# A change to a kernel

A Trainium2 kernel in raw Bass. Each change is traced through the code before it is run; then its result is given, and at the end why.

## The inputs

From the reference program:

~~~python
kernel_name = 'mk_conv_preact_d2_conv_nhwc128_1a83eb'
~~~

The reference program's inputs, by name, type and shape:

~~~text
x: float32 [4, 32, 128, 128]
L0_conv_norm1_w: float32 [1]
L0_conv_norm1_b: float32 [1]
L0_conv_Kcw: float32 [1, 32, 32, 17, 2]
L0_conv_Ksw: float32 [32, 1]
L0_conv_Qcw: float32 [1, 32, 32, 17, 2]
L0_conv_Qsw: float32 [32, 1]
L0_conv_Vcw: float32 [1, 32, 32, 17, 2]
L0_conv_Vsw: float32 [32, 1]
L0_conv_Pcw: float32 [32, 1, 64, 33, 2]
L0_conv_Psw: float32 [1, 32]
L0_conv_attn_w: float32 [1]
L0_conv_attn_b: float32 [1]
L0_conv_norm2_w: float32 [1]
L0_conv_norm2_b: float32 [1]
L0_conv_m0cw: float32 [1, 1, 64, 33, 2]
L0_conv_m0sw: float32 [1, 1]
L0_conv_m1cw: float32 [1, 1, 64, 33, 2]
L0_conv_m1sw: float32 [1, 1]
L0_conv_mon_w: float32 [1]
L0_conv_mon_b: float32 [1]
L1_conv_weight_real: float32 [32, 32, 128, 65]
L1_conv_weight_imag: float32 [32, 32, 128, 65]
~~~

## The kernel

This version passes the check below. Parts that the changes do not touch are left out, as marked.

~~~python
import math
import numpy as np
import concourse.bass as bass
from concourse import mybir
from contextlib import ExitStack
F32 = mybir.dt.float32
ALU = mybir.AluOpType
ACT = mybir.ActivationFunctionType
AX = mybir.AxisListType
NB, NT, NHD = 4, 32, 32
HH = WW = 128
NI = NB * NT
NG = 32
KW, KH = 33, 64
M2 = KW * KH
KP = 64 + KW
ROOT2 = math.sqrt(2.0)
# ... lines 18 to 22 left out
GI = 8
NGRP = NI // GI
GPB = NT // GI
EPS = 1e-5
KWF = WW // 2 + 1
CB = 2
NBLK = (KW + 1) // CB
MB = CB * KH
PB = 4
NCK = NHD // PB
SL = 2
# ... lines 34 to 39 stand in the diff
    n = np.arange(128)
    k = np.concatenate([np.arange(32), np.arange(-32, 0)])
    j = np.arange(KW)
# ... lines 43 to 57 left out
    part = np.arange(128)[:, None]
    c["dsel"] = np.concatenate([part // PB == np.arange(NT)[None, :], part % PB == np.arange(PB)[None, :]], 1) * 1.0
    c["ones"] = np.ones((128, 128))
# ... lines 61 to 67 stand in the diff
            for o, ko in enumerate(rows_out):
                for s in (0, 1):
                    if ki == ko:
# ... lines 71 to 128 left out
class Chain:
    def __init__(self, eng, sem):
        self.eng, self.sem, self.n = eng, sem, 0
    def link(self, ins):
        self.n += 1
        ins.then_inc(self.sem, 1)
        self.eng.wait_ge(self.sem, self.n)
# ... lines 136 to 151 left out
def wait(eng, sem, value):
    if not (isinstance(value, int) and value <= 0):
        eng.wait_ge(sem, value)
# ... lines 155 to 161 left out
def build(nc, a, c, out):
# ... lines 163 to 176 left out
    os_ = dram("os_", (HH, 4, NT, NB * 32))
# ... lines 178 to 180 left out
    def sems(name, n):
        return [sem(f"{name}_{i}") for i in range(n)]
    def sem(name):
        assert name not in names
        names.add(name)
        h = nc.alloc_semaphore(name=name)
        if name not in POOL_TRANSFERS:
            held.append(h)
        return h
    with top:
        def keep(name, shape):
            return top.enter_context(nc.sbuf_tensor(name, shape, F32))
# ... lines 193 to 209 left out
        pa = keep("pa", [128, KW, 2, KH])
# ... lines 211 to 217 left out
        room = keep("room", [128, 4 * M2])
# ... lines 219 to 227 left out
        with ExitStack() as p1:
            def sb(name, shape):
                return p1.enter_context(nc.sbuf_tensor(name, shape, F32))
            def pb(name, shape):
                return p1.enter_context(nc.psum_tensor(name, shape, F32))
# ... lines 233 to 263 left out
            s_x = sems("image_rows_loaded", 2)
            s_xd = sems("row_group_loaded", GPB)
            s_w = sem("weights_loaded")
            s_f1 = sem("h_transform_done")
            s_e1 = sem("h_transform_copied")
            s_f2 = sem("w_transform_done")
            s_e2 = sem("w_transform_copied")
            s_xs = sems("spectrum_stored", 2)
# ... lines 272 to 278 left out
            s_col = sem("weight_columns_ready")
# ... lines 280 to 293 left out
            def _(sp):
# ... lines 295 to 297 left out
                def load(b):
                    for u in range(GPB):
                        wait(sp, s_f1, GPB * b + u + 1 - GPB)
                        sp.dma_start(xd[:, u, :].rearrange("h (g w) -> h g w", g=GI),
                                     x[bass.ds((b * GPB + u) * GI, GI)].rearrange("g h w -> h g w")).then_inc(s_xd[u], 16)
# ... lines 303 to 305 left out
                def spectra_back(b):
                    for q in s_xs:
                        sp.wait_ge(q, 16 * (GPB // 2) * (b + 1))
                    sp.dma_start(room[32 * b:32 * b + 32, 0:2 * M2], xs[32 * b:32 * b + 32].rearrange("i m k -> i (m k)")).then_inc(s_xt, 16)
# ... lines 310 to 316 left out
            def _(pool):
                def store(b):
                    for u in range(GPB):
                        g = GPB * b + u
                        pool.wait_ge(s_e2, g + 1)
                        pool.dma_start(xs[bass.ds(g * GI, GI)].rearrange("i m k -> m i k"),
                                       xst[:, u % 2]).then_inc(s_xs[u % 2], 16)
                per_batch(pool, store)
                for q in s_xs:
                    pool.wait_ge(q, 16 * NGRP // 2)
            @block.scalar
            def _(act):
                for n, t in kept:
                    act.dma_start(t[:, :], c[n]).then_inc(s_const, 16)
                for i, n in enumerate(SCALARS):
                    src = a["L0_conv_" + n]
                    act.dma_start(sc[:, i:i + 1], bass.AP(src.tensor, 0, [[0, 128], [1, 1]])).then_inc(s_const, 16)
                for t, n in ((symv, "symv"), (symr, "symr"), (cm, "cm")):
                    act.dma_start(t[:, :], c[n]).then_inc(s_w, 16)
                for i, n in enumerate(("Ksw", "Qsw", "Vsw", "Psw")):
                    src = a["L0_conv_" + n]
                    act.dma_start(hs[:, i:i + 1], bass.AP(src.tensor, 0, [[1, NHD], [1, 1]])).then_inc(s_w, 16)
                    if i < 2:
                        act.dma_start(rows[:, i, :], bass.AP(src.tensor, 0, [[0, 128], [1, NHD]])).then_inc(s_w, 16)
                for i, n in enumerate(("Kcw", "Qcw", "Vcw")):
                    act.dma_start(kvq[:, i, :], a["L0_conv_" + n].rearrange("a n h w r -> (a n) (h w r)")).then_inc(s_w, 16)
                for i, n in enumerate(("m0cw", "m1cw")):
                    act.dma_start(mst[:, i].rearrange("h w r -> h (w r)"), a["L0_conv_" + n].rearrange("a n h w r -> (a n h) (w r)")).then_inc(s_mst, 16)
                act.dma_start(praw, a["L0_conv_Pcw"].rearrange("n a h w r -> (n a) h w r")).then_inc(s_w, 16)
# ... lines 346 to 349 left out
                def copy_w(b, u):
# ... lines 351 to 353 left out
                    act.activation(xst[:, u % 2], f2[u % 2][:, :].rearrange("m (i k) -> m i k", i=GI),
                                   ACT.Copy).then_inc(s_e2, 1)
                xg = xa.rearrange("p (h g q) -> p g h q", g=NG, q=4)
                def normalise(n):
                    act.activation(xg[:, n], xg[:, n], ACT.Identity, scale=gs[:, 2, n:n + 1], bias=gs[:, 3, n:n + 1]).then_inc(s_xa, 1)
                act.wait_ge(s_rw, 1)
                def copy(b):
                    for u in range(GPB):
# ... lines 362 to 364 left out
                        act.activation(yb[:, u % 2], f1[u % 2][:, :].rearrange("w (i r k) -> w r i k", i=GI, r=2),
                                       ACT.Copy, scale=rt[:, 0, b:b + 1]).then_inc(s_dc, 1)
                        act.wait_ge(s_dc, g + 1)
                        act.activation(yb[:, u % 2, 0, :, 0:1], yb[:, u % 2, 0, :, 0:1],
                                       ACT.Identity, bias=rt[:, 1, b:b + 1]).then_inc(s_e1, 1)
# ... lines 370 to 380 left out
            def _(pe):
# ... lines 382 to 396 left out
                pe.wait_ge(s_col, 1)
# ... lines 398 to 436 left out
            def _(dve):
# ... lines 438 to 574 left out
        with ExitStack() as p2:
            def sb(name, shape):
                return p2.enter_context(nc.sbuf_tensor(name, shape, F32))
            def pb(name, shape):
                return p2.enter_context(nc.psum_tensor(name, shape, F32))
# ... lines 580 to 629 left out
            FRONT = 2
            BESIDE = [2 if j < KW - FRONT - NZ + 2 else 1 if j < NZ - 2 else 0 for j in range(NZ)]
            def beside(j):
                first = FRONT + sum(BESIDE[:j])
                return range(first, first + BESIDE[j])
            @block.sync
            def _(sp):
# ... lines 637 to 669 left out
            def _(pool):
# ... lines 671 to 693 left out
            def _(act):
# ... lines 695 to 736 left out
            def _(pe):
# ... lines 738 to 807 left out
            def _(dve):
# ... lines 809 to 863 left out
        with ExitStack() as p3:
            def sb(name, shape):
                return p3.enter_context(nc.sbuf_tensor(name, shape, F32))
            def pb(name, shape):
                return p3.enter_context(nc.psum_tensor(name, shape, F32))
# ... lines 869 to 872 left out
            sq = sb("sq", [128, 512])
# ... lines 874 to 887 left out
            def _(sp):
                for blk in range(2, NBLK):
                    wait(sp, s_qp, NPL * (blk - 1))
                    wait(sp, s_q, ND * (blk - 1))
                    load_block(sp, blk)
                    if blk == 2:
                        sp.wait_ge(s_qu, 1)
                        sp.dma_start(room[:, 0:2 * M2], xs.rearrange("i m k -> i (m k)")).then_inc(s_x4, 16)
                        sp.dma_start(room[:, 2 * M2:4 * M2], bass.AP(mpl.tensor, 0, [[0, 128], [1, 2 * M2]])).then_inc(s_m0, 16)
            @block.gpsimd
            def _(pool):
                for blk in range(NBLK):
                    m = width(blk)
                    pool.wait_ge(s_blk[blk % 2], 16 * (NB + 1) * (blk // 2 + 1))
                    for n in range(NPL):
                        t = NPL * blk + n
                        if t < 2:
                            continue
                        wait(pool, s_qpu, t - 1)
                        nc.gpsimd.tensor_tensor(q2[:, t % 2, :, :, 0:m], bc(weights(blk, n), 2, NB), spectra(blk), ALU.mult).then_inc(s_qp, 1)
            @block.scalar
            def _(act):
                act.wait_ge(s_am, 2)
                act.activation(at[:, :], skip, ACT.Copy).then_inc(s_at, 1)
                act.wait_ge(s_cb, 1)
                act.activation(v1("cbeta"), pm[1][:, 0:1], ACT.Copy).then_inc(s_cv, 1)
                act.wait_ge(s_cv, 1)
                for blk in range(NBLK):
                    u, m = blk % 2, width(blk)
                    for t in range(MIXB * blk, min(MIX3, MIXB * blk + MIXB)):
                        copy_mixed(act, t, pm, ms, sq, s_mm, s_mc, s_ms, s_sq, 0)
                    act.wait_ge(s_qpu, NPL * (blk + 1))
                    wait(act, s_ac, blk - 1)
                    act.activation(a0[:, u, 0:m], acc[u][:, 0:m], ACT.Copy).then_inc(s_a0, 1)
                for q in s_ms:
                    act.wait_ge(q, 16 * MIX3 // 2)
            @block.tensor
            def _(pe):
# ... lines 926 to 959 left out
            def _(dve):
# ... lines 961 to 964 left out
                def combine(blk):
                    u, m = blk % 2, width(blk)
                    dve.wait_ge(s_a0, blk + 1)
                    first = a0[:, u, 0:m].rearrange("p (w h) -> p w h", h=KH)
                    up, down = (acc[u][:, r * m:r * m + m].rearrange("p (w h) -> p w h", h=KH) for r in (1, 2))
                    dst = pa[:, CB * blk:CB * blk + m // KH]
# ... lines 971 to 991 left out
        cols = fac.enter_context(nc.sbuf_tensor("cols", [128, 2, 4, 2, NI], F32))
# ... lines 993 to 999 left out
        def product(ch, V, dst, src, t, lo, hi):
# ... lines 1001 to 1007 left out
            last = V.tensor_tensor(dst[:, lo:hi, 1], dst[:, lo:hi, 1], tr, ALU.add)
            if lo == 0:
                ch.link(last)
                last = V.memset(dst[:, 0, 0:2, 0:1], 0.0)
            return last
        def square_sum(act, done, n, junk, src, into, scale=1.0):
# ... lines 1014 to 1019 left out
        with ExitStack() as p4:
            def sb(name, shape):
                return p4.enter_context(nc.sbuf_tensor(name, shape, F32))
            def pb(name, shape):
                return p4.enter_context(nc.psum_tensor(name, shape, F32))
# ... lines 1025 to 1039 left out
            s_col = sem("mixed_column0_ready")
# ... lines 1041 to 1052 left out
            def _(sp):
                for u in range(GPB):
                    sp.dma_start(mg5[:, u], mixr[:, u * GI:u * GI + GI, :]).then_inc(s_mg5[u], 16)
            @block.gpsimd
            def _(pool):
                for h in dead:
                    pool.sem_clear(h)
            @block.tensor
            def _(pe):
# ... lines 1062 to 1099 left out
            def _(act):
# ... lines 1101 to 1161 left out
            def _(dve):
# ... lines 1163 to 1168 left out
                def residual(j):
                    lo, hi = kw_of(j)
                    first = max(lo, 1)
# ... lines 1172 to 1227 left out
                V.tensor_tensor(dcm[:, 0:1], e1, t, ALU.subtract).then_inc(s_dc, 1)
# ... lines 1229 to 1242 left out
        def inverse_h(pe, b, u, ts, pz, s_ts, s_s1, s_z):
            g = GPB * b + u
            pe.wait_ge(s_ts, g + 1)
# ... lines 1246 to 1257 left out
        yt = ahead.enter_context(nc.sbuf_tensor("yt6", [128, KW, 2, KH], F32))
        s_yt = sem("hidden_columns_loaded")
        s_qh, s_mg7 = sem("p7_matrix_loaded"), sems("p7_images_loaded", 2)
        with ExitStack() as p5:
            def sb(name, shape):
                return p5.enter_context(nc.sbuf_tensor(name, shape, F32))
            def pb(name, shape):
                return p5.enter_context(nc.psum_tensor(name, shape, F32))
# ... lines 1266 to 1269 left out
            sq = sb("sq5", [128, 2, GI, WW])
# ... lines 1271 to 1281 left out
            s_ts, s_s1, s_z, s_s2 = sem("p5_spectra_staged"), sem("p5_rows_done"), sem("p5_rows_copied_back"), sem("p5_pixels_done")
# ... lines 1283 to 1285 left out
            s_f1, s_e1, s_f2, s_e2, s_yo = sem("p5_h_transform_done"), sem("p5_h_transform_copied"), sem("p5_w_transform_done"), sem("p5_w_transform_copied"), sems("hidden_spectrum_stored", GPB)
# ... lines 1287 to 1291 left out
            def _(sp):
                sp.dma_start(ph[:, :], c["ph"]).then_inc(s_ph, 16)
                def load(b):
                    for u in range(GPB):
                        g = GPB * b + u
                        wait(sp, s_m5, g + 1 - GPB)
                        sp.dma_start(mg[:, u], mixr[:, bass.ds(g * GI, GI), :]).then_inc(s_mg[u], 16)
                def hidden_back(b):
                    for q in s_yo:
                        sp.wait_ge(q, 16 * (b + 1))
                    sp.dma_start(yt[32 * b:32 * b + 32].rearrange("p w r h -> p (w r h)"), ys[32 * b:32 * b + 32].rearrange("i m k -> i (m k)")).then_inc(s_yt, 16)
                load(1)
                sp.dma_start(room[:, 2 * M2:4 * M2], bass.AP(mpl.tensor, 2 * M2, [[0, 128], [1, 2 * M2]])).then_inc(s_m1, 16)
                load(2)
                hidden_back(0)
                load(3)
                for b in range(1, NB):
                    hidden_back(b)
            @block.gpsimd
            def _(pool):
                def stage(b, u):
                    g = GPB * b + u
                    wait(pool, s_s1, g - 1)
                    nc.gpsimd.tensor_copy(ts[:, u % 2], tt[:, :, bass.ds(g * GI, GI)]).then_inc(s_ts, 1)
                def store(b, u):
                    g = GPB * b + u
                    pool.wait_ge(s_e2, g + 1)
                    pool.dma_start(ys[bass.ds(g * GI, GI)].rearrange("i m k -> m i k"), yo[:, u]).then_inc(s_yo[u], 16)
                def body(b):
                    for u in range(GPB):
                        lagged(b, u, 0, stage)
                        lagged(b, u, 2, store)
                each_batch(body)
                store(NB - 1, GPB - 2)
                store(NB - 1, GPB - 1)
                for q in s_yo:
                    pool.wait_ge(q, 16 * NGRP // GPB)
            @block.tensor
            def _(pe):
                def forward_h(b, u):
                    g = GPB * b + u
                    pe.wait_ge(s_y, g + 1)
                    wait(pe, s_e1, g)
# ... lines 1335 to 1337 left out
                def forward_w(b, u):
                    g = GPB * b + u
                    pe.wait_ge(s_e1, g + 1)
# ... lines 1341 to 1354 left out
                pe.wait_ge(s_rd, NGRP)
                pe.wait_ge(s_sn, NGRP)
                nc.tensor.matmul(pq[:, 0:1], ysq[:, :], ones[:, 0:1], start=True, stop=True).then_inc(s_q5, 1)
            @block.scalar
            def _(act):
                def rows_back(b, u):
# ... lines 1361 to 1363 left out
                    act.activation(zs[0:KP, u % 2], pz[0:KP, :].rearrange("m (i h) -> m i h", i=GI), ACT.Copy).then_inc(s_z, 1)
                def forward_copy(b, u):
# ... lines 1366 to 1370 left out
                    act.activation(odd[:, u % 2], v[:, :, 33:65], ACT.Copy).then_inc(s_e1, 1)
                def sines_copy(b, u):
# ... lines 1373 to 1375 left out
                    act.activation(sines[:, u % 2], pq[0:2 * KW, 0:32 * GI].rearrange("m (i k) -> m i k", i=GI), ACT.Copy).then_inc(s_sn, 1)
                def gelu(b, u):
# ... lines 1378 to 1382 left out
                    act.activation(sq[:, u % 2], yall[:, g * GI:g * GI + GI, :], ACT.Square).then_inc(s_sqd, 1)
# ... lines 1384 to 1393 left out
            def _(dve):
                V = nc.vector
                V.memset(pz[32:64, :], 0.0).then_inc(s_pz, 1)
                def scale(b, u):
# ... lines 1398 to 1400 left out
                    V.tensor_tensor(pre[:, u % 2], mg[:, u], bc(c1b[:, bass.ds(g * GI, GI)], 2, WW), ALU.mult).then_inc(s_m5, 1)
# ... lines 1402 to 1406 left out
                def sum_squares(b, u):
                    g = GPB * b + u
                    dve.wait_ge(s_sqd, g + 1)
                    V.reduce_sum(ysq[:, bass.ds(g * GI, GI)], sq[:, u % 2], axis=AX.X).then_inc(s_rd, 1)
                def copy_out(b, u):
# ... lines 1412 to 1418 left out
                    V.tensor_tensor(yo[:, u, :, 63:31:-1], P[:, :, 1:33], Q, ALU.subtract).then_inc(s_e2, 1)
# ... lines 1420 to 1431 left out
        with ExitStack() as p6:
            def sb(name, shape):
                return p6.enter_context(nc.sbuf_tensor(name, shape, F32))
            def pb(name, shape):
                return p6.enter_context(nc.psum_tensor(name, shape, F32))
# ... lines 1437 to 1456 left out
            def _(sp):
                sp.dma_start(qh[:, :], c["qh"]).then_inc(s_qh, 16)
                for v, src in enumerate((mixd, x)):
                    sp.dma_start(pair0[:, v], src[0:GI].rearrange("i h w -> h i w")).then_inc(s_mg7[0], 16)
            @block.tensor
            def _(pe):
                pe.wait_ge(s_z, 1)
                nc.tensor.transpose(psy[:, 0:128], zp[:, 0].rearrange("p r h -> p (r h)"), ident[:, :]).then_inc(s_sa, 1)
                pe.wait_ge(s_cs, 1)
                nc.tensor.matmul(psy[:, 128:256], cs[:, :], sym[:, :], start=True, stop=True).then_inc(s_sc, 1)
                n = 0
                for q, chunks in enumerate(ROWS):
                    pe.wait_ge(s_zp, q + 1)
                    for j in chunks:
                        lo, hi = kw_of(j)
                        wait(pe, s_trc, n - 3)
                        for kw in range(lo, hi):
                            m = nc.tensor.transpose(ps[n % 4][:, 128 * (kw - lo):128 * (kw - lo) + 128], zp[:, kw].rearrange("p r h -> p (r h)"), ident[:, :])
                        m.then_inc(s_tr, 1)
                        n += 1
                pe.wait_ge(s_dg, 1)
                nc.tensor.matmul(pbc[:, 0:128], ones[:, :], dg[:, :], start=True, stop=True).then_inc(s_bc, 1)
            @block.scalar
            def _(act):
# ... lines 1481 to 1489 left out
                A.activation(pa[:, :, :, :], pa[:, :, :, :], ACT.Copy, scale=v1("g")).then_inc(s_pg, 1)
                product_energy(0, 1)
                act.wait_ge(s_sa, 1)
                A.activation(cs[:, :], psy[:, 0:128], ACT.Copy).then_inc(s_cs, 1)
# ... lines 1494 to 1501 left out
                for chunks in ROWS:
                    for j in chunks:
                        lo, hi = kw_of(j)
                        act.wait_ge(s_tr, n + 1)
                        A.activation(tt[:, lo:hi], ps[n % 4][:, 0:128 * (hi - lo)].rearrange("p (j i) -> p j i", i=NI), ACT.Copy).then_inc(s_trc, 1)
# ... lines 1507 to 1509 left out
            def _(dve):
# ... lines 1511 to 1515 left out
                for g, (lo, hi) in enumerate(COLS):
                    if g == 0:
                        dve.wait_ge(s_yt, 16 * NB)
                    last = product(ch, V, zp, yt, t6[:, g % 2], lo, hi)
                    last.then_inc(s_z, 1)
# ... lines 1521 to 1530 left out
                    first = max(lo, 1)
# ... lines 1532 to 1549 left out
                def rows_ready(q):
                    lo, hi = kw_of(ROWS[q][0])[0], kw_of(ROWS[q][-1])[1]
                    return V.scalar_tensor_tensor(zp[:, lo:hi], zp[:, lo:hi], r, pa[:, lo:hi], ALU.mult, ALU.add)
# ... lines 1553 to 1556 left out
                ch.link(V.tensor_tensor(mean, mean, t, ALU.subtract))
                ch.link(rows_ready(len(ROWS) - 1))
                V.tensor_tensor(zp[DC], zp[DC], mean, ALU.add).then_inc(s_zp, 1)
                V.tensor_scalar(dg[:, :], ident[:, :], c2, None, ALU.mult).then_inc(s_dg, 1)
                dve.wait_ge(s_bc, 1)
                ch.link(V.tensor_copy(c1b[:, :], pbc[:, 0:128]))
# ... lines 1563 to 1569 stand in the diff
                return p7.enter_context(nc.sbuf_tensor(name, shape, F32))
            def pb(name, shape):
                return p7.enter_context(nc.psum_tensor(name, shape, F32))
            pair1 = spare.rearrange("p (v i w) -> p v i w", v=2, i=GI)
# ... lines 1574 to 1576 left out
            pz = pb("pz7", [128, GI * 128])
            pi = pb("pi7", [128, GI * 128])
            pf = pb("pf7", [128, GI * 128])
            s_mg = s_mg7
            s_ts, s_s1, s_z, s_s2 = sem("p7_spectra_staged"), sem("p7_rows_done"), sem("p7_rows_copied_back"), sem("p7_pixels_done")
            s_m7 = sem("p7_mixed_and_input_joined")
            s_q7 = sem("p7_parts_added")
# ... lines 1584 to 1590 stand in the diff
            def _(sp):
                def load(b, u):
                    g = GPB * b + u
                    if g == 0:
                        return
                    wait(sp, s_q7, g - 1)
                    sp.dma_start(mg[u % 2], mixr[:, bass.ds(g * GI, GI), :]).then_inc(s_mg[u % 2], 16)
                    sp.dma_start(xg[u % 2], xr7[:, bass.ds(g * GI, GI), :]).then_inc(s_mg[u % 2], 16)
# ... lines 1599 to 1605 stand in the diff
                pe.wait_ge(s_pz, 1)
                def forward_h(b, u):
                    g = GPB * b + u
                    pe.wait_ge(s_add, g + 1)
                    wait(pe, s_e1, g)
                    for i in range(GI):
                        m = nc.tensor.matmul(pf[:, 128 * i:128 * i + 128], yall[:, g * GI + i, :], qh[:, :], start=True, stop=True)
                    m.then_inc(s_f1, 1)
                def body(b):
                    for u in range(GPB):
                        lagged(b, u, 0, lambda c_, v: inverse_h(pe, c_, v, ts, pz, s_ts, s_s1, s_z))
                        lagged(b, u, 1, forward_h)
                        lagged(b, u, 0, lambda c_, v: inverse_w(pe, c_, v, zs, pi, s_z, s_s2, s_add))
                each_batch(body)
                forward_h(NB - 1, GPB - 1)
            @block.scalar
            def _(act):
                def stage(b, u):
                    g = GPB * b + u
                    wait(act, s_s1, g - 1)
                    act.activation(ts[:, u % 2], tt[:, :, bass.ds(g * GI, GI)], ACT.Copy).then_inc(s_ts, 1)
                def rows_back(b, u):
# ... lines 1628 to 1630 left out
                    act.activation(zs[0:KP, u % 2], pz[0:KP, :].rearrange("m (i h) -> m i h", i=GI), ACT.Copy).then_inc(s_z, 1)
                def forward_copy(b, u):
                    g = GPB * b + u
                    act.wait_ge(s_f1, g + 1)
                    v = pf[:, :].rearrange("w (i k) -> w i k", i=GI)
                    act.activation(y1[:, bass.ds(g * GI, GI), 0:65], v[:, :, 0:65], ACT.Copy)
# ... lines 1637 to 1644 stand in the diff
                        lagged(b, u, 0, stage)
                        lagged(b, u, 2, forward_copy)
                each_batch(body)
# ... lines 1648 to 1650 left out
                act.wait_ge(s_sq7, NGRP)
            @block.vector
            def _(dve):
                V = nc.vector
                V.memset(pz[32:64, :], 0.0).then_inc(s_pz, 1)
                V.memset(y1[:, :, 65:130:64], 0.0)
                def hidden(b, u):
# ... lines 1658 to 1668 left out
                    m.then_inc(s_q7, 1)
                    dve.wait_ge(s_q7, g + 1)
                    dve.wait_ge(s_s2, g + 1)
                    V.tensor_tensor(y, y, pi[:, :].rearrange("h (i w) -> h i w", i=GI), ALU.add).then_inc(s_add, 1)
                def body(b):
# ... lines 1674 to 1697 stand in the diff
            od = flat[:, 0:GPB * 1024].rearrange("p (u f m) -> p u f m", u=GPB, f=4)
# ... lines 1699 to 1751 stand in the diff
                    sp.dma_start(t[:, :], c[n]).then_inc(s_eo, 16)
                for q in s_os:
                    sp.wait_ge(q, 32 * NCHK // 2)
                def load(b, u):
                    g = GPB * b + u
                    wait(sp, s_h, g + 1 - GPB)
                    sp.dma_start(od[:, u], os_[:, :, bass.ds(2 * g, 2), :].rearrange("s f o m -> s f (o m)")).then_inc(s_od[u], 16)
                def store(b, u):
                    g = GPB * b + u
                    sp.wait_ge(s_fin, g + 1)
                    for i in range(NB):
                        sp.dma_start(xob[:, i, bass.ds(2 * g, 2), :], yb[:, i, bass.ds(2 * g, 2), :]).then_inc(s_st, 16)
# ... lines 1764 to 1767 left out
                per_batch(sp, body)
                for k in (3, 2, 1):
                    store(NB - 1, GPB - k)
# ... lines 1771 to 1805 stand in the diff
                                for p in range(2):
                                    for half in range(2):
                                        b = 2 * half + j
                                        at = KWF if s == 0 else (2 * KWF if p == 0 else 0)
                                        o = 512 * q + 2 * KWF * j
                                        g = 32 * (2 * p + half)
                                        m = nc.tensor.matmul(px[u][g:g + 32, o:o + 2 * KWF], cols[:, u, q if p == 0 else 3 - q, s, 32 * b:32 * b + 32],
                                                             wbat[:, b, at:at + 2 * KWF], start=(s == 0), stop=(s == 1))
                    m.then_inc(s_sp, 1)
                def mix(c_, u, turn):
                    pe.wait_ge(s_w[u], 64 * (turn + 1))
# ... lines 1817 to 1819 left out
                    for q in range(SL):
                        for kw in range(KWF):
                            g, m = kw % 4, kw // 4
# ... lines 1823 to 1830 stand in the diff
                        mix(2 * i + u, u, i)
                        spectrum(2 * i + u + 2, u)
                pe.wait_ge(s_eo, 32)
# ... lines 1834 to 1855 left out
            def spectrum_rows(c_, p, half):
                u = c_ % 2
                g = 32 * (2 * p + half)
                src = px[u][g:g + 32, :].rearrange("i (q x) -> i q x", q=SL)[:, :, 0:4 * KWF].rearrange("i q (b c w) -> i b q c w", b=2, c=2)
                re, im = (xsl[u][64 * p + 32 * r:64 * p + 32 * r + 32, p, 2 * half:2 * half + 2] for r in range(2))
                return src, re, im
            def mixed(c_):
                v = po[c_ % 2][:, :].rearrange("p (q x) -> p q x", q=SL)[:, :, 0:16 * 17]
# ... lines 1864 to 1872 stand in the diff
                    wait(act, s_ms, c_ - 1)
                    for half in range(2):
                        src, re, im = spectrum_rows(c_, 0, half)
                        for b in range(2):
                            act.activation(re[:, b].rearrange("i q c w -> i q (c w)"), src[:, b].rearrange("i q c w -> i q (c w)"), ACT.Copy)
                        act.activation(im[:, :, :, 0], src[:, :, :, 1], ACT.Copy)
                        m = act.activation(im[:, :, :, 1], src[:, :, :, 0], ACT.Copy, scale=-1.0)
# ... lines 1880 to 1882 left out
                for c_ in range(NCHK):
                    act.wait_ge(s_ms, c_ + 1)
                    if c_ + 2 < NCHK:
                        load_weights(act, 1, c_ + 2)
                    act.wait_ge(s_oc, c_ + 1)
                    act.activation(neg[:, c_ % 2].rearrange("p q b c w -> p q (b c) w"), mixed(c_)[:, :, 1].rearrange("p q b c w -> p q (b c) w"), ACT.Copy).then_inc(s_nc, 1)
                    if c_ + 2 < NCHK:
                        rows(c_ + 2)
                def rows_copy(b, u):
# ... lines 1892 to 1894 left out
                    act.activation(zz[:, u % 2], px[u % 2][:, :].rearrange("k (j e) -> k j e", j=GI), ACT.Copy).then_inc(s_hc, 1)
                def body(b):
                    for u in range(GPB):
                        rows_copy(b, u)
                per_batch(act, body)
            @block.vector
# ... lines 1901 to 1916 stand in the diff
                ch.link(V.tensor_copy(gs[:, 0:2, :], px[1][:, 0:2 * NB].rearrange("p (a b) -> p a b", a=2)))
                ch.link(V.tensor_tensor(gs[:, 2, :], gs[:, 0, :], gs[:, 0, :], ALU.mult))
                ch.link(V.tensor_tensor(gs[:, 2, :], gs[:, 1, :], gs[:, 2, :], ALU.subtract))
                root.rsqrt(dve, ch, V, gs[:, 2, :], gs[:, 2, :])
                dve.wait_ge(s_ld, 32)
                V.tensor_tensor(wbat[:, :, :], bc(wide[:, :], 1, NB), bc(gs[:, 2, :], 2, 4 * KWF), ALU.mult).then_inc(s_wb, 1)
                y0 = y1[:, :, 0].rearrange("w (b i) -> w b i", b=NB)
                V.tensor_tensor(y0, y0, bc(gs[:, 0, :], 2, NT), ALU.subtract).then_inc(s_b0, 1)
                dve.wait_ge(s_zero, 2)
                def rows(c_):
                    dve.wait_ge(s_sp, c_ + 1)
                    wait(dve, s_ms, c_ - 1)
                    for half in range(2):
                        src, re, im = spectrum_rows(c_, 1, half)
                        for b in range(2):
                            V.tensor_copy(re[:, b].rearrange("i q c w -> i q (c w)"), src[:, b].rearrange("i q c w -> i q (c w)"))
                        V.tensor_copy(im[:, :, :, 0], src[:, :, :, 1])
                        m = V.tensor_scalar(im[:, :, :, 1], src[:, :, :, 0], -1.0, None, ALU.mult)
                    m.then_inc(s_xd, 1)
                pt8 = Chain(dve, s_pt8)
                def pairs(c_):
# ... lines 1938 to 1944 stand in the diff
                        E, O = (osl[:, u, e, q].rearrange("p b (c w) -> p b c w", c=2) for e in range(2))
                        flat_in = [t[:, :, :, 0:16].rearrange("p b c w -> p (b c) w") for t in (P, N)]
                        flat_out = [t.rearrange("p b c w -> p (b c) w") for t in (E, O)]
                        m = V.tensor_tensor(flat_out[0], flat_in[0], flat_in[1], ALU.add)
                        if last and q == 0:
                            m = V.tensor_tensor(flat_out[1], flat_in[0], flat_in[1], ALU.subtract)
                        else:
                            V.tensor_tensor(O[:, :, 0], P[:, :, 1, 0:16], N[:, :, 1, 0:16], ALU.subtract)
                            m = V.tensor_tensor(O[:, :, 1], N[:, :, 0, 0:16], P[:, :, 0, 0:16], ALU.subtract)
                    pt8.link(m)
                    for q in range(SL):
                        P, N = v[0:32, q, 0], neg[0:32, u, q if last else 1 - q]
                        V.tensor_tensor(osl[0:32, u, 0, q, :, 16], P[:, :, 0, 16], N[:, :, 0, 16], ALU.add)
                        c = 0 if last and q == 0 else 1
# ... lines 1959 to 1996 left out
~~~

## The check

Each version is built for the chip and then run in the instruction-level simulator with its race detector on. The run must end, and the outputs must be finite and agree with the reference within bounds. A version can fail by a data race, a semaphore race, a deadlock, NaN or inf, wrong values, a read of memory that it has not written, or a refusal by the build. The simulator fills memory that was never written with NaN and refuses most reads of bytes that still belong to an earlier tile.

## Change 1, to the kernel above

~~~diff
--- before.py
+++ after.py
@@ -34,6 +34,7 @@
 NCHK = HH // 2 // SL
 SM = SL * KWF
 NP = HH // 2
+TURN8 = (0, NCHK - 1) + tuple(range(1, NCHK - 1))
 SCALARS = ["norm1_w", "norm1_b", "attn_w", "attn_b", "norm2_w", "norm2_b", "m0sw", "m1sw", "mon_w", "mon_b"]
 def constants():
     c = {}
@@ -61,7 +62,7 @@
     b = np.arange(128) // 32
     c["bmean"] = (b[:, None] == b[None, :]) / 32.0
     c["sel"] = (np.arange(128)[:, None] == 32 * np.arange(4)[None, :]) * 1.0
-    c["gmean"] = (n[:, None] // 4 == n[None, :] // 4) / 4.0
+    c["gmean"] = (n[:, None] // 4 == n[None, :] // 4) / (4.0 * NT)
     def sym(rows_in, rows_out):
         m = np.zeros((2, len(rows_in), 2, len(rows_out)))
         for a, ki in enumerate(rows_in):
@@ -1563,7 +1564,34 @@
         ahead.close()
         fwd = ExitStack()
         y1 = fwd.enter_context(nc.sbuf_tensor("y1", [128, NI, 130], F32))
-        en8 = fwd.enter_context(nc.sbuf_tensor("en8", [128, 2, NGRP], F32))
+        y1p = y1[:, :, :].rearrange("w i (s k) -> w i s k", s=2)
+        en8 = fwd.enter_context(nc.sbuf_tensor("en8", [128, NGRP, 2], F32))
+        mo = fwd.enter_context(nc.sbuf_tensor("mo8", [128, 2, NB], F32))
+        gmean = fwd.enter_context(nc.sbuf_tensor("gmean", [128, 128], F32))
+        wide = fwd.enter_context(nc.sbuf_tensor("wide", [128, 4 * KWF], F32))
+        flat = room
+        wsl = [flat[:, v * NT * SM:(v + 1) * NT * SM].rearrange("p (o m) -> p o m", o=NT) for v in range(2)]
+        XS = 2 * NB * SL * 2 * KWF
+        pflat = pa[:, :, :, :].rearrange("p w r h -> p (w r h)")
+        xsl = [pflat[:, v * XS:(v + 1) * XS].rearrange("p (z b q c w) -> p z b q c w", z=2, b=NB, q=SL, c=2) for v in range(2)]
+        s_ld, s_mo8 = sem("p8_matrices_loaded"), sem("p8_moments_ready")
+        s_w, s_zero = sems("weight_chunk_loaded", 2), sem("chunk_buffers_cleared")
+        def load_weights(eng, p, c_):
+            u, k = c_ % 2, TURN8[c_]
+            if p == 1:
+                row0, step = HH // 2 - SL * (k + 1), 1
+            elif k < NCHK - 1:
+                row0, step = HH // 2 + 1 + SL * k, 1
+            else:
+                row0, step = HH // 2, HH // 2 - 1
+            for r, w in enumerate((a["L1_conv_weight_real"], a["L1_conv_weight_imag"])):
+                q = slice(64 * p + 32 * r, 64 * p + 32 * r + 32)
+                if step == 1:
+                    src, dst = bass.AP(w.tensor, row0 * KWF, [[NT * HH * KWF, NT], [HH * KWF, NT], [1, SM]]), wsl[u][q]
+                else:
+                    src = bass.AP(w.tensor, row0 * KWF, [[NT * HH * KWF, NT], [HH * KWF, NT], [step * KWF, SL], [1, KWF]])
+                    dst = wsl[u][q].rearrange("p o (q w) -> p o q w", q=SL)
+                eng.dma_start(dst, src).then_inc(s_w[u], 16)
         spare = pa[:, :, :, :].rearrange("p w r h -> p (w r h)")[:, 0:2 * GI * WW]
         with ExitStack() as p7:
             def sb(name, shape):
@@ -1584,7 +1612,7 @@
             s_add = sem("layer0_output_ready")
             s_f1, s_e1, s_sq7 = sem("p7_h_transform_done"), sem("p7_h_transform_copied"), sem("p7_squares_summed")
             s_pz = sem("p7_gap_cleared")
-            sq7 = pb("sq7", [128, 2, GI, 64])
+            sq7 = pb("sq7", [128, GI, 128])
             block = p7.enter_context(nc.Block())
             xr7 = x.rearrange("i h w -> h i w")
             @block.sync
@@ -1599,7 +1627,18 @@
                 def body(b):
                     for u in range(GPB):
                         load(b, u)
+                for t, n in ((gmean, "gmean"), (wide, "wide")):
+                    sp.dma_start(t[:, :], c[n]).then_inc(s_ld, 16)
                 each_batch(body)
+                sp.wait_ge(s_ts, NGRP)
+                for c_ in range(2):
+                    for p in range(2):
+                        load_weights(sp, p, c_)
+            @block.gpsimd
+            def _(pool):
+                pool.wait_ge(s_q7, NGRP)
+                for v in range(2):
+                    nc.gpsimd.memset(xsl[v], 0.0).then_inc(s_zero, 1)
             @block.tensor
             def _(pe):
                 pe.wait_ge(s_qh, 16)
@@ -1637,8 +1676,9 @@
                     act.activation(y1[:, bass.ds(g * GI, GI), 66:129], v[:, :, 65:128], ACT.Copy).then_inc(s_e1, 1)
                     act.wait_ge(s_e1, g + 1)
                     wait(act, s_sq7, g)
-                    act.activation(sq7[:, 0], y1[:, bass.ds(g * GI, GI), 0:64], ACT.Square, accum_out=en8[:, 0, bass.ds(g, 1)])
-                    act.activation(sq7[:, 1, :, 0:63], y1[:, bass.ds(g * GI, GI), 66:129], ACT.Square, accum_out=en8[:, 1, bass.ds(g, 1)]).then_inc(s_sq7, 1)
+                    act.activation(sq7[:, :, 126:128], y1[:, bass.ds(g * GI, GI), 0:65:64], ACT.Square, accum_out=en8[:, g, 0:1])
+                    act.activation(sq7[:, :, 0:126].rearrange("w i (s k) -> w i s k", s=2), y1p[:, g * GI:g * GI + GI, :, 1:64], ACT.Square, scale=ROOT2,
+                                   accum_out=en8[:, g, 1:2]).then_inc(s_sq7, 1)
                 def body(b):
                     for u in range(GPB):
                         lagged(b, u, 1, rows_back)
@@ -1674,24 +1714,17 @@
                     for u in range(GPB):
                         hidden(b, u)
                 each_batch(body)
+                dve.wait_ge(s_e1, NGRP)
+                V.reduce_sum(mo[:, 0, :], y1[:, :, 0].rearrange("w (b i) -> w b i", b=NB), axis=AX.X)
+                dve.wait_ge(s_sq7, NGRP)
+                V.reduce_sum(mo[:, 1, :], en8[:, :, :].rearrange("w (b q) s -> w b (q s)", b=NB), axis=AX.X).then_inc(s_mo8, 1)
         with ExitStack() as p8:
             def sb(name, shape):
                 return p8.enter_context(nc.sbuf_tensor(name, shape, F32))
             def pb(name, shape):
                 return p8.enter_context(nc.psum_tensor(name, shape, F32))
-            flat = room
-            wsl = [flat[:, v * NT * SM:(v + 1) * NT * SM].rearrange("p (o m) -> p o m", o=NT) for v in range(2)]
-            XS = 2 * NB * SL * 2 * KWF
-            pflat = pa[:, :, :, :].rearrange("p w r h -> p (w r h)")
-            xsl = [pflat[:, v * XS:(v + 1) * XS].rearrange("p (z b q c w) -> p z b q c w", z=2, b=NB, q=SL, c=2) for v in range(2)]
-            sq = sb("sq8", [128, NI, 2])
-            en2 = sb("en8b", [128, NB, 2])
-            enb = sb("en8c", [128, NB])
-            mo = sb("mo8", [128, 2, NB])
             gs = sb("gs8", [128, 3, NB])
-            wide = sb("wide", [128, 4 * KWF])
             wbat = sb("wbat", [128, NB, 4 * KWF])
-            gmean = sb("gmean", [128, 128])
             eo, cf = sb("eo", [128, 128]), sb("cf", [128, 128])
             osl = sb("osl", [128, 2, 2, SL, NB, 32])
             neg = sb("neg", [128, 2, SL, NB, 2, 17])
@@ -1699,53 +1732,38 @@
             zz = flat[:, GPB * 1024:GPB * 1024 + 2048].rearrange("p (u j h) -> p u j h", u=2, j=GI)
             px = [pb(f"px8_{i}", [128, 1024]) for i in range(2)]
             po = [pb(f"po8_{i}", [128, 1024]) for i in range(2)]
-            s_ld, s_eo = sem("p8_matrices_loaded"), sem("inverse_matrices_loaded")
-            s_v8, s_mo8, s_gm8 = sem("p8_vector_steps"), sem("p8_moments_ready"), sem("p8_group_moments_ready")
+            s_eo = sem("inverse_matrices_loaded")
+            s_v8, s_gm8 = sem("p8_vector_steps"), sem("p8_group_moments_ready")
             root = Root(sem("p8_root_asked"), sem("p8_root_given"))
             s_b0, s_wb = sem("row0_less_mean"), sem("scaled_matrices_ready")
-            s_w = sems("weight_chunk_loaded", 2)
+            s_col0 = sem("first_columns_copied")
             s_col, s_sp = sem("chunk_columns_copied"), sem("chunk_spectrum_done")
             s_xa, s_xd = sem("upper_rows_copied"), sem("lower_rows_copied")
-            s_zero = sem("chunk_buffers_cleared")
             s_ms, s_nc, s_oc, s_pt8 = sem("chunk_mixed"), sem("lower_mixed_copied"), sem("mixed_chunk_paired"), sem("p8_pair_steps")
             s_os = sems("mixed_chunk_stored", 2)
             s_od, s_h, s_hc = sems("pair_spectra_loaded", GPB), sem("last_rows_done"), sem("last_rows_copied")
             s_px, s_fin, s_st = sem("last_pixels_done"), sem("output_ready"), sem("output_stored")
             block = p8.enter_context(nc.Block())
+            y1v = y1[:, :, :].rearrange("w i (s k) -> w k s i", s=2)
+            def columns(c_):
+                k = TURN8[c_]
+                near = y1v[:, SL * k + 1:SL * k + 3]
+                return near, near if k < NCHK - 1 else y1v[:, 0:64:63]
             xob = xo.rearrange("(b o) h w -> h b o w", b=NB)
             yb = yall[:, :, :].rearrange("h (b o) w -> h b o w", b=NB)
-            def load_weights(eng, p, c_):
-                u = c_ % 2
-                if p == 1:
-                    row0, step = HH // 2 - SL * (c_ + 1), 1
-                elif c_ < NCHK - 1:
-                    row0, step = HH // 2 + 1 + SL * c_, 1
-                else:
-                    row0, step = HH // 2, HH // 2 - 1
-                for r, w in enumerate((a["L1_conv_weight_real"], a["L1_conv_weight_imag"])):
-                    q = slice(64 * p + 32 * r, 64 * p + 32 * r + 32)
-                    if step == 1:
-                        src, dst = bass.AP(w.tensor, row0 * KWF, [[NT * HH * KWF, NT], [HH * KWF, NT], [1, SM]]), wsl[u][q]
-                    else:
-                        src = bass.AP(w.tensor, row0 * KWF, [[NT * HH * KWF, NT], [HH * KWF, NT], [step * KWF, SL], [1, KWF]])
-                        dst = wsl[u][q].rearrange("p o (q w) -> p o q w", q=SL)
-                    eng.dma_start(dst, src).then_inc(s_w[u], 16)
             @block.sync
             def _(sp):
-                for t, n in ((gmean, "gmean"), (wide, "wide")):
-                    sp.dma_start(t[:, :], c[n]).then_inc(s_ld, 16)
                 def store_pairs(c_):
-                    u = c_ % 2
+                    u, k = c_ % 2, TURN8[c_]
                     sp.wait_ge(s_oc, c_ + 3)
                     n = NT * 4 * NB * 32
                     for e in range(2):
-                        sp.dma_start(bass.AP(os_.tensor, (NP * e + SL * c_) * n, [[NB * 32, 128], [n, SL], [1, NB * 32]]),
+                        sp.dma_start(bass.AP(os_.tensor, (NP * e + SL * k) * n, [[NB * 32, 128], [n, SL], [1, NB * 32]]),
                                      osl[:, u, e].rearrange("p q b m -> p q (b m)")).then_inc(s_os[u], 16)
-                for c_ in range(NCHK):
+                for c_ in range(2, NCHK):
                     wait(sp, s_ms, c_ - 1)
                     load_weights(sp, 0, c_)
-                    if c_ >= 2:
-                        store_pairs(c_ - 2)
+                    store_pairs(c_ - 2)
                 for c_ in range(NCHK - 2, NCHK):
                     store_pairs(c_)
                 for t, n in ((eo, "eo"), (cf, "cf")):
@@ -1771,35 +1789,25 @@
                 sp.wait_ge(s_st, 16 * NB * NGRP)
             @block.gpsimd
             def _(pool):
-                y1v = y1[:, :, :].rearrange("w i (s k) -> w k s i", s=2)
-                def columns(c_):
-                    u = c_ % 2
+                for c_ in range(2, NCHK + 2):
                     wait(pool, s_sp, c_ - 1)
                     if c_ < NCHK:
-                        near = y1v[:, SL * c_ + 1:SL * c_ + 3]
-                        if c_ == NCHK - 1:
-                            pool.wait_ge(s_b0, 1)
-                        nc.gpsimd.tensor_copy(cols[:, u, 0:2], near if c_ < NCHK - 1 else y1v[:, 0:64:63])
-                        nc.gpsimd.tensor_copy(cols[:, u, 2:4], near).then_inc(s_col, 1)
+                        near, far = columns(c_)
+                        nc.gpsimd.tensor_copy(cols[:, c_ % 2, 0:2], far)
+                        nc.gpsimd.tensor_copy(cols[:, c_ % 2, 2:4], near).then_inc(s_col, 1)
                     else:
-                        nc.gpsimd.memset(cols[:, u, 0, 0, 0:1], 0.0).then_inc(s_col, 1)
-                columns(0)
-                columns(1)
-                for v in range(2):
-                    pool.wait_ge(s_col, 2)
-                    wait(pool, s_zero, v)
-                    nc.gpsimd.memset(xsl[v], 0.0).then_inc(s_zero, 1)
-                pool.wait_ge(s_zero, 2)
-                for c_ in range(NCHK):
-                    columns(c_ + 2)
+                        nc.gpsimd.memset(cols[:, c_ % 2, 0, 0, 0:1], 0.0).then_inc(s_col, 1)
             @block.tensor
             def _(pe):
                 pe.wait_ge(s_ld, 32)
                 pe.wait_ge(s_mo8, 1)
                 nc.tensor.matmul(px[1][:, 0:2 * NB], gmean[:, :], mo[:, :, :].rearrange("p a b -> p (a b)"), start=True, stop=True).then_inc(s_gm8, 1)
                 pe.wait_ge(s_wb, 1)
-                def spectrum(c_, u):
-                    pe.wait_ge(s_col, c_ + 1)
+                def spectrum(c_, u, first=False):
+                    if first:
+                        pe.wait_ge(s_col0, c_ + 1)
+                    else:
+                        pe.wait_ge(s_col, c_ - 1)
                     for q in range(SL):
                         for j in range(2):
                             for s in range(2):
@@ -1823,8 +1831,8 @@
                             e = nc.tensor.matmul(po[u][32 * g:32 * g + 32, 512 * q + 16 * m:512 * q + 16 * m + 16],
                                                  wsl[u][:, :, q * KWF + KWF - 1 - kw], xsl[u][:, :, :, q, :, kw], start=True, stop=True)
                     e.then_inc(s_ms, 1)
-                spectrum(0, 0)
-                spectrum(1, 1)
+                spectrum(0, 0, True)
+                spectrum(1, 1, True)
                 pe.wait_ge(s_zero, 2)
                 with pe.Fori(0, NCHK // 2) as i:
                     for u in range(2):
@@ -1864,9 +1872,14 @@
                 return v.rearrange("p q (w z b c) -> p q z b c w", z=2, b=NB, c=2)
             @block.scalar
             def _(act):
-                load_weights(act, 1, 0)
-                load_weights(act, 1, 1)
+                def first_columns(c_):
+                    near, far = columns(c_)
+                    act.activation(cols[:, c_, 0:2], far, ACT.Copy)
+                    act.activation(cols[:, c_, 2:4], near, ACT.Copy).then_inc(s_col0, 1)
+                first_columns(0)
                 root.serve(act, nc.scalar, gs[:, 2, :])
+                act.wait_ge(s_b0, 1)
+                first_columns(1)
                 act.wait_ge(s_zero, 2)
                 def rows(c_):
                     act.wait_ge(s_sp, c_ + 1)
@@ -1901,16 +1914,6 @@
             def _(dve):
                 ch = Chain(dve, s_v8)
                 V = nc.vector
-                ch.link(V.reduce_sum(mo[:, 0, :], y1[:, :, 0].rearrange("w (b i) -> w b i", b=NB), axis=AX.X))
-                ch.link(V.tensor_tensor(sq[:, :, :], y1[:, :, 0:65:64], y1[:, :, 0:65:64], ALU.mult))
-                ch.link(V.reduce_sum(en2[:, :, :], sq[:, :, :].rearrange("w (b i) k -> w b k i", b=NB), axis=AX.X))
-                ch.link(V.reduce_sum(mo[:, 1, :], en8[:, 0, :].rearrange("w (b q) -> w b q", b=NB), axis=AX.X))
-                ch.link(V.reduce_sum(enb[:, :], en8[:, 1, :].rearrange("w (b q) -> w b q", b=NB), axis=AX.X))
-                ch.link(V.tensor_tensor(mo[:, 1, :], mo[:, 1, :], enb[:, :], ALU.add))
-                ch.link(V.tensor_scalar(mo[:, 1, :], mo[:, 1, :], 2.0, None, ALU.mult))
-                ch.link(V.tensor_tensor(mo[:, 1, :], mo[:, 1, :], en2[:, :, 0], ALU.subtract))
-                ch.link(V.tensor_tensor(mo[:, 1, :], mo[:, 1, :], en2[:, :, 1], ALU.add))
-                V.tensor_scalar(mo[:, :, :], mo[:, :, :], 1.0 / NT, None, ALU.mult).then_inc(s_mo8, 1)
                 for v in range(2):
                     V.memset(po[v][:, :].rearrange("p (q x) -> p q x", q=SL)[:, :, 256:272], 0.0).then_inc(s_oc, 1)
                 dve.wait_ge(s_gm8, 1)
@@ -1938,7 +1941,7 @@
                     u = c_ % 2
                     dve.wait_ge(s_nc, c_ + 1)
                     wait(dve, s_os[u], 32 * (c_ // 2))
-                    last = c_ == NCHK - 1
+                    last = TURN8[c_] == NCHK - 1
                     v = mixed(c_)
                     for q in range(SL):
                         P, N = v[:, q, 0], neg[:, u, q if last else 1 - q]
~~~

### Trace

1. Hunks in diff order.
 - `TURN8 = (0, 31, 1, ..., 30)` (NCHK = 32).
 - `gmean` gains a factor 1/NT.
 - `en8` becomes [128, 16, 2]. `mo`, `gmean` and `wide` move into `fwd`. The views `wsl` (room) and `xsl` (pa), four semaphore names and `load_weights` move ahead of p7.
 - PSUM `sq7` becomes [128, 8, 128].
 - p7 sync loads `gmean`, `wide` and the first two weight chunks. A p7 gpsimd body clears `xsl`.
 - The square sums are regrouped, and p7 vector reduces into `mo`.
 - p8 drops its tensors and DVE moment chain, and adds `s_col0` and `columns`.
 - p8 sync starts at chunk 2 and stores at `SL * k`. Pool copies chunks 2 to 33. PE waits on `s_col0` or `s_col`. ACT copies chunks 0 and 1. `last` uses TURN8.

2. Are the square sums the same quantity? A y1 row is 130 wide: real 0..64, imaginary 65..129, with 65 and 129 set to zero. `0:65:64` gives elements 0 and 64 with weight 1. `y1p[..., :, 1:64]` gives 1..63 and 66..128, and `scale=ROOT2` inside Square gives weight 2. The old form was 2(sum over 0..63 + imaginary) - e0 + e64, which is equal. Output shapes are [128,8,2] and [128,8,2,63], matching 2 and 126 columns.

3. Is the PSUM use legal? `sq7` is 1024 fp32, 4 KiB, two banks, as before. With `pz`, `pi` and `pf` at 4 KiB each the sum is 16 KiB, eight banks. Writes are 4-byte from ScalarE, which the Trainium skill's PSUM page allows. Only ACT writes `sq7`, and the two writes use disjoint columns (0..125, 126..127). The previous pair is closed by `wait(act, s_sq7, g)`.

4. `en8[:, g, 0:1]`: may g be a runtime value here? `yall[:, g * GI + i, :]` indexes the same way in p7, and `yall[:, g * GI:g * GI + GI, :]` slices the same way in p5. Both accumulator columns are written for all 16 groups.

5. p7 vector tail. `dve.wait_ge(s_e1, NGRP)` precedes the read of `y1[:, :, 0]`. That column is written by the first forward copy, and the increment sits on the following ACT instruction. ScalarE's queue is strict FIFO, and `s_e1` is also what ACT itself waits for before squaring. `s_sq7` at 16 covers `en8`. The view `w (b q) s -> w b (q s)` has q step 2 and s step 1, so it merges to 8 elements; the output is [128, 4]. The two reductions do not depend on each other. The old `1.0 / NT` scaling is now in `gmean`, and both moments are linear in it, so the values agree. Can DVE block here? `forward_h` of the last group needs `s_add` 16, already issued by the DVE body, so no cycle forms.

6. `xsl` clearing. XS = 2*4*2*2*65 = 2080; two make 4160 of pa's 4224 floats. They overlap `spare` (0..2047), which is `pair1`. Pool waits `s_q7` at 16. The loader reuses a pair on `wait(sp, s_q7, g - 1)`, so `s_q7` marks the end of a pair's reads. Group 15 is therefore consumed before the memset. Two increments on `s_zero` meet `wait_ge(s_zero, 2)` on PE, ACT and DVE. Closed.

7. Early weight loads into room. 2*32*130 = 8320 of 8448 floats, so nearly the whole of room. The wait is `s_ts` 16, the end of every read of `tt` by ACT. Could something else in room still be live, such as `pair0`? Its declaration is left out. `pair0` is loaded at the start of p6 with no wait, so it cannot share bytes that p6 is still using, and the second half of room was filled with the second half of `mpl` in p5. `cols` has exactly 2048 floats, the size of such a pair, and no printed line writes it in p7. This is indirect evidence. It stays the main unseen point, and no printed line shows a conflict.

8. `s_w` counts. Sync issues p = 0, 1 for c = 0 and 1, two DMAs each: 64 on each semaphore. PE's turn 0 waits for the full 64. The next increments come from sync after `s_ms` 1 and from ACT after `s_ms` 1, hence after PE passed that wait. Turn 1 makes 128. For c = 2, `s_ms` 1 says mix(0) has finished with `wsl[0]`. Closed.

9. Load rows. k = 31, p = 1: row 0. k = 31, p = 0: rows 64 and 127. k = 30, p = 0: 125 and 126. Each is the old addressing with k in place of c.

10. `gmean` and `wide`: two DMAs give `s_ld` 32, awaited by PE and DVE, and both tensors live in `fwd`, so p8 reads the same bytes.

11. Space. Growth in p7 is 512 + 1040 + 32 = 1584 bytes. Old p8 held `wbat` 4160, `osl` 4096, `neg` 2176, `eo`/`cf` 1024, `sq` 1024, `wide` 1040 and `gmean` 512 beside the same `y1`. The p7 list is left out; from shapes, `ts` is about 2112 and `zs` 8192, which with the growth stays below that. No exact total can be formed.

12. First columns. ACT copies chunk 0 from rows 1 and 2, both parts, while DVE later writes row 0: disjoint elements. Chunk 1 is k = 31: near is rows 63, 64, and far is `0:64:63`, rows 0 and 63. Row 0 needs the mean removed, and `act.wait_ge(s_b0, 1)` stands before `first_columns(1)`. Does this close a cycle? DVE reaches `s_b0` after `s_gm8`, the root exchange and `s_ld`. ACT serves the root before waiting, and PE's `s_gm8` matmul needs only p7 results. No cycle.

13. PE and Pool counts. spectrum(0) and (1) wait `s_col0` 1 and 2. Pool at c = 2 waits `s_sp` 1, copies into `cols[:, 0]`, and `s_col` becomes 1; spectrum(2) waits 1. Middle: c = 17 waits `s_sp` 16, makes `s_col` 16, and PE waits 16. Last: c = 33 makes 32, and PE waits 32. ACT's write of `cols[:, 0]` precedes Pool's through `s_col0` then `s_sp`. Pool's chunks use k = 1..30, rows 3..62, never row 0, so the dropped `s_b0` wait is not needed.

14. px[1]: the moments are copied to `gs` by DVE before `s_wb`, and PE waits for that before spectrum(1). Closed.

15. Order of results. `last` is now true at c = 1, matching its columns and weights. Stores go to `SL * k`, and TURN8 is a permutation, so every row of `os_` is stored once. Each pairs call rewrites both 16-wide halves of E and O, so a special chunk early leaves nothing stale in `osl`. `xsl` positions do not depend on k. Lines after `c = 0 if last and q == 0 else 1` are left out.

16. p8 sync. c = 2 waits `s_ms` 1, loads, then store_pairs(0) waits `s_oc` 3 (two memsets and pair 0). The last two stores follow at 33 and 34. Loading at c = 31 needs `s_ms` 30, and earlier stores need only earlier pairs. No cycle. `Chain(dve, s_v8)` starts from zero with the removed links gone, and no printed wait uses its old totals.

17. Weighing. No printed line yields a fault. The riskiest new access is the weight DMA into room during p7, closed for `tt` by `sp.wait_ge(s_ts, NGRP)`; the residual risks are a hidden tenant of room and hidden code tied to chunk order. The forecast is a pass.

Verdict before the run: it passes the check (chance of passing: 84 in 100).

### Result

The version passed the check. It also gave the right result on a Trainium2 chip.

## Why change 1 passed

A near version failed with a semaphore race:

~~~text
SemaphoreRace: Pool (I-7232) increments semaphore 119:chunk_columns_copied from 2 to 3 and is not ordered after PE (I-7364)'s wait for it >= 2, which can be met by Activation (I-8138) (incremented it to 2) and also by this update: on hardware the wait may pass after either.
~~~

From that version to this one:

~~~diff
--- before.py
+++ after.py
@@ -1737,4 +1737,5 @@
             root = Root(sem("p8_root_asked"), sem("p8_root_given"))
             s_b0, s_wb = sem("row0_less_mean"), sem("scaled_matrices_ready")
+            s_col0 = sem("first_columns_copied")
             s_col, s_sp = sem("chunk_columns_copied"), sem("chunk_spectrum_done")
             s_xa, s_xd = sem("upper_rows_copied"), sem("lower_rows_copied")
@@ -1803,6 +1804,9 @@
                 nc.tensor.matmul(px[1][:, 0:2 * NB], gmean[:, :], mo[:, :, :].rearrange("p a b -> p (a b)"), start=True, stop=True).then_inc(s_gm8, 1)
                 pe.wait_ge(s_wb, 1)
-                def spectrum(c_, u):
-                    pe.wait_ge(s_col, c_ + 1)
+                def spectrum(c_, u, first=False):
+                    if first:
+                        pe.wait_ge(s_col0, c_ + 1)
+                    else:
+                        pe.wait_ge(s_col, c_ - 1)
                     for q in range(SL):
                         for j in range(2):
@@ -1828,6 +1832,6 @@
                                                  wsl[u][:, :, q * KWF + KWF - 1 - kw], xsl[u][:, :, :, q, :, kw], start=True, stop=True)
                     e.then_inc(s_ms, 1)
-                spectrum(0, 0)
-                spectrum(1, 1)
+                spectrum(0, 0, True)
+                spectrum(1, 1, True)
                 pe.wait_ge(s_zero, 2)
                 with pe.Fori(0, NCHK // 2) as i:
@@ -1872,5 +1876,5 @@
                     near, far = columns(c_)
                     act.activation(cols[:, c_, 0:2], far, ACT.Copy)
-                    act.activation(cols[:, c_, 2:4], near, ACT.Copy).then_inc(s_col, 1)
+                    act.activation(cols[:, c_, 2:4], near, ACT.Copy).then_inc(s_col0, 1)
                 first_columns(0)
                 root.serve(act, nc.scalar, gs[:, 2, :])
@@ -1920,6 +1924,4 @@
                 dve.wait_ge(s_ld, 32)
                 V.tensor_tensor(wbat[:, :, :], bc(wide[:, :], 1, NB), bc(gs[:, 2, :], 2, 4 * KWF), ALU.mult).then_inc(s_wb, 1)
-                dve.wait_ge(s_v8, ch.n)
-                dve.wait_ge(s_col, 1)
                 y0 = y1[:, :, 0].rearrange("w (b i) -> w b i", b=NB)
                 V.tensor_tensor(y0, y0, bc(gs[:, 0, :], 2, NT), ALU.subtract).then_inc(s_b0, 1)
~~~

It holds because the two engines that fill `cols` now count on separate semaphores. The risky place is the handover from ACT's chunks 0 and 1 to Pool's chunks 2 and up.

In the near version `first_columns` incremented `s_col`, and so did Pool. PE's second spectrum waited for `s_col` >= 2. Pool's copy for chunk 2 waits only `s_sp` >= 1, which spectrum(0) gives, so nothing puts it after that wait or after ACT's `first_columns(1)`, which is itself held by `s_b0`. Either increment could be the second, and PE could read `cols[:, 1]` before ACT had filled it. The message names this: Pool's 2 to 3 against PE's wait >= 2, with Activation as the intended setter. The rule, from the message, is that an increment must be ordered after any wait it could also satisfy, or after the increments which that wait counted.

Here `.then_inc(s_col0, 1)` and `pe.wait_ge(s_col0, c_ + 1)` serve chunks 0 and 1. `pe.wait_ge(s_col, c_ - 1)` counts Pool alone: 1 at chunk 2, 32 at the dummy chunk 33. A single engine's compute increments come in order. `cols[:, 0]` is still safe to overwrite, since `s_col0` precedes spectrum(0) and Pool waits for its `s_sp`.

The trace in hindsight. The forecast was right. Step 13 decided it: it recounts `s_col0` 1 and 2, then `s_col` 1, 16 and 32, and orders ACT's write before Pool's. It did not say why one shared counter would fail, which is the fault of the near version. Two steps are loose: in step 9 the load for k = 31, p = 1 starts at row 0 and covers rows 0 and 1, and in step 1 Pool copies only chunks 2 to 31, since 32 and 33 are dummy memsets. Step 7 rested on a guess about who shares room with the early weight loads, step 11 on a p7 tensor list left out, step 6 on the left-out reads before `s_q7`, and step 15 on the left-out tail of `pairs`. The result settles those doubts: the build found space, and the simulator met no race or stale read. The chip run gave right values, which fits but does not prove every ordering.

To carry over. When the first few fills of a buffer move to a second engine, check whether both engines increment one semaphore. If the later engine's increment is ordered neither after the consumer's wait on the earlier one nor after the increments which that wait counts, give each producer its own semaphore and recount the thresholds.
